# A change to a kernel

A Trainium2 kernel in raw Bass. Each change is traced through the code before it is run; then its result is given, and at the end why.

## The inputs

From the reference program:

~~~python
kernel_name = 'mk_gnn_ffn_d1_gnn_r64_172ed7'
~~~

The reference program's inputs, by name, type and shape:

~~~text
x: float32 [128, 768]
src: int32 [4096]
dst: int32 [4096]
L0_gnn_W1: float32 [768, 6144]
L0_gnn_a_src1: float32 [8, 768]
L0_gnn_a_dst1: float32 [8, 768]
L0_gnn_b1: float32 [6144]
L0_gnn_W2: float32 [6144, 768]
L0_gnn_a_src2: float32 [1, 768]
L0_gnn_a_dst2: float32 [1, 768]
L0_gnn_b2: float32 [768]
L0_ffn_Wg: float32 [768, 8]
L0_ffn_bg: float32 [8]
L0_ffn_W1: float32 [8, 768, 3072]
L0_ffn_b1: float32 [8, 3072]
L0_ffn_W2: float32 [8, 3072, 768]
L0_ffn_b2: float32 [8, 768]
L0_ffn_Wv: float32 [768]
L0_ffn_bv: float32 []
L0_ffn_Wm: float32 [768]
L0_ffn_bm: float32 []
L0_ffn_Wo: float32 [2, 768]
L0_ffn_bo: float32 [768]
L0_ffn_bk_scale: float32 []
~~~

## The kernel

This version passes the check below. Parts that the changes do not touch are left out, as marked.

~~~python
import concourse.bass as bass
from concourse import mybir
from contextlib import ExitStack
P = 128
N = 128
D = 768
HEADS = 8
EDGES = 4096
EXPERTS = 8
HID = 3072
KT = D // P
HB = D // 2
QU = HID // D
CAP = 64
# ... lines 15 to 18 left out
KEEP = 12
# ... lines 20 to 25 left out
CH = N // CL
BACK = 32
CP = BACK + CH
GC = 4
# ... lines 30 to 36 stand in the diff
CHUNKS = KT
DOWN = 2 * QU
LOADS = CHUNKS + DOWN
# ... lines 40 to 42 left out
def gnn_moe_kernel(nc, x, src, dst, gw1, gas1, gad1, gb1, gw2, gas2, gad2, gb2,
                   wg, bg, w1, b1, w2, b2, wv, bv, wm, bm, wo, bo, bks, out):
    f32, f32r, bf16, i32 = mybir.dt.float32, mybir.dt.float32r, mybir.dt.bfloat16, mybir.dt.int32
    ALU, ACT = mybir.AluOpType, mybir.ActivationFunctionType
    AX = mybir.AxisListType.X
    V, S, G, T = nc.vector, nc.scalar, nc.gpsimd, nc.tensor
    ctx = ExitStack()
    with ctx:
        ctx.enter_context(nc.allow_non_contiguous_dma(reason="the gate's columns, 768 words each"))
        def sem(name):
            return ctx.enter_context(nc.semaphore(name))
        base = (nc.sbuf_base + 31) // 32 * 32
        ctx.enter_context(nc.sbuf_tensor("slab", [P, (nc.sbuf_usable_end - base - 64) // 4], f32))
        top = [base]
# ... lines 57 to 61 left out
        def place(name, shape, dt=f32):
            t = nc.alloc_sbuf_tensor_at(name, shape, dt, offset=top[0])
            top[0] += size(shape, dt)
            return t
        def region(tenants):
            first, end, got = top[0], top[0], []
            for tensors in tenants:
                top[0] = first
                got += [place(*t) for t in tensors]
                end = max(end, top[0])
            top[0] = end
            return got
        moe_base = top[0]
# ... lines 75 to 77 left out
        src_hot, dst_hot, early_rows, eluT, _ = region([
            [("src_hot", [P, 8, P], bf16), ("dst_hot", [P, 8, P], bf16), ("early_rows", [1, 3, 2, D])],
            [("eluT", [P, (HEADS - 1) * KT, P]), ("gap", [P, D])]])
        first_slot = top[0]
        place("ring", [P, RING, 3, D])
        slot, row = 3 * D * 4, D * 4
        at_ring = first_slot - moe_base
        at_elu = at_ring - HEADS * row
        slots = [nc.alloc_sbuf_tensor_at(f"slot{i}", [P, 3, D], f32, offset=first_slot + i * slot)
                 for i in range(RING)]
        chunk_at = (HEADS * row, (HEADS + 4) * row, 0, 4 * row, at_elu + 3 * row, at_elu + 7 * row)
        lower_at = tuple(at_ring + i * slot for i in (5, 6, 7, 8, 1, 2, 3, 4))
        chunks = [nc.alloc_sbuf_tensor_at(f"chunk{i}", [P, HID], f32, offset=moe_base + at)
                  for i, at in enumerate(chunk_at)]
        lowers = [nc.alloc_sbuf_tensor_at(f"lower{i}", [P, 3, D], f32, offset=moe_base + at)
# ... lines 93 to 107 stand in the diff
              ("cf_th", [CP, CL + 1, 2]), ("cf_q", [CP, 3, CL, 2]), ("cf_r", [CP, CL]), ("cf_a", [CP, CL, 2]),
              ("cf_d", [CH, CL, 2]), ("cf_c", [CH, CL, 2]), ("cf_g", [CH, CL, 2]), ("cf_e", [CH, CL]),
              ("cf_f", [P, CL, 2]), ("cf_pre", [2, GC, GC, 4, 4]), ("cf_px", [2, GC, 4, 2, 4]),
# ... lines 111 to 117 stand in the diff
             ("free_i", [P, P], i32),
             ("edges_i", [P, 2, EDGES // P], i32), ("edges_f", [P, 2, EDGES // P])],
            [("extra1", [P, HID])]])
        gb2_rows, stage_rows, extra0 = region([
            [("gb2_rows", [P, 2, D]), ("stage_rows", [1, 2, D])],
            [("extra0", [P, HID])]])
        x1 = place("x1", [P, D])
# ... lines 125 to 131 stand in the diff
            [("spare", [P, 3, GROUP, P]), ("h2_sb", [P, D])],
# ... lines 133 to 193 stand in the diff
        assert top[0] <= nc.sbuf_usable_end, (top[0], nc.sbuf_usable_end)
        ps = ctx.enter_context(nc.psum_tensor("ps", [P, 8, 512], f32))
        def col(i, n=1):
            return small[:, i:i + n]
        SUM, MEAN, VAR, RSTD, MX, SS, RS = 0, 1, 2, 3, 4, 12, 20
        HSUM, BASE, SHARE, SQUARES, FIRST = 36, 37, 38, 39, 41
        TOPP, VSUM, VSLOT, SCORE, VBASE, SMAX, IDX, HALFSUM = 28, 29, 30, 31, 32, 33, 34, 35
# ... lines 201 to 203 left out
        moe_in = [sem(f"moe_in{i}") for i in range(LOADS)]
        lead_in = [sem(f"lead_in{i}") for i in range(LOADS)]
        second_in = [sem(f"second_in{i}") for i in range(LOADS)]
        up_done = sem("up_done")
        used = sem("used")
# ... lines 209 to 211 left out
        end_rows_in, end_spread = sem("end_rows_in"), sem("end_spread")
# ... lines 213 to 215 left out
        iota_done, pool_ones = sem("iota_done"), sem("pool_ones")
        dve_step = sem("dve_step")
        consts = sem("consts")
# ... lines 219 to 225 stand in the diff
        alpha_used = sem("alpha_used")
        att_scores, att_shift, att_exp = sem("att_scores"), sem("att_shift"), sem("att_exp")
        att_prob, att_turned, att_ready = sem("att_prob"), sem("att_turned"), sem("att_ready")
# ... lines 229 to 232 left out
        mean2_ready, squares, base_ready = sem("mean2_ready"), sem("squares"), sem("base_ready")
        base_half, out2_sum, first_hot, first_rank = sem("base_half"), sem("out2_sum"), sem("first_hot"), sem("first_rank")
        logit_done, gate_in, gate_exp = sem("logit_done"), sem("gate_in"), sem("gate_exp")
        onehot_ready, rank_done, hot_T_ready = sem("onehot_ready"), sem("rank_done"), sem("hot_T_ready")
# ... lines 237 to 247 left out
        first_dot, top_ready, hot_turned = sem("first_dot"), sem("top_ready"), sem("hot_turned")
# ... lines 249 to 254 left out
        def used_after(r):
            return GNN_HALVES + LOADS * r
# ... lines 257 to 260 left out
        def _(sp):
            def gnn_half(n):
# ... lines 263 to 265 left out
                else:
                    at = (unit - HEADS) * D + half * 3 * P
                    rows_ = gw2[at:at + 3 * P, :]
                return rows_.rearrange("(k p) c -> p k c", p=P)
            def load_small():
# ... lines 271 to 286 stand in the diff
                if i < CHUNKS:
                    sp.dma_start(upper_homes[i][:, :], w1[e, i * P:(i + 1) * P, :]).then_inc(landed[i], 16)
                else:
                    u, b = (i - CHUNKS) // 2, (i - CHUNKS) % 2
# ... lines 291 to 300 stand in the diff
                if n == 0:
                    for k in range(3):
                        sp.dma_start(slots[0][:, k, :], gnn_half(0)[:, k, :]).then_inc(first_in[k], 16)
                else:
                    sp.dma_start(slots[n % RING][:, :, :], gnn_half(n)).then_inc(gnn_in[n % RING], 16)
                if n == 1:
                    for j, vectors in enumerate((gas1, gad1)):
                        sp.dma_start(early_rows[0:1, :, j, :], vectors[0:EARLY, :].unsqueeze(0)).then_inc(early_in, 16)
                if n == 5:
                    load_small()
                if n == 22:
                    sp.wait_ge(spread, HEADS + 1)
                    sp.wait_ge(bias_done, 1)
                    sp.wait_ge(hot_ready, 4)
                    load(1, 1, 1, second_in, chunks_2nd, lowers_2nd)
                if n == 23:
                    sp.wait_ge(alpha_used, HEADS // 2)
                    sp.wait_ge(agg_done, HEADS)
                    load(0, 0, 2, lead_in, chunks, lowers)
                if n == 24:
                    sp.wait_ge(alpha_used, HEADS)
                    load(0, 0, 0, lead_in, chunks, lowers)
                if n == 25:
                    sp.wait_ge(x_based, 1)
                    load(1, 1, 0, second_in, chunks_2nd, lowers_2nd)
                if n == 29:
                    sp.wait_ge(used, 2 * HEADS + 6)
                    load(0, 0, 1, lead_in, chunks, lowers)
            for i, consumed in ((6, 24), (7, 25), (3, 25), (8, 26), (9, 27), (5, 28), (10, 29), (4, 30), (11, 30),
                                (12, 32), (13, 32)):
                sp.wait_ge(used, consumed)
# ... lines 332 to 344 stand in the diff
            rounds = sp.value_load(route[0:1, 0:1], min_val=ROUNDS, max_val=ROUNDS + 1)
            expert = sp.value_load(route[0:1, 1:2], min_val=0, max_val=EXPERTS - 1)
            with sp.If(rounds > ROUNDS):
                load_round(ROUNDS, expert)
            sp.end_ifs()
            sp.wait_ge(final_ready, 1)
            sp.dma_start(out, xc[:, :]).then_inc(out_done, 16)
            sp.wait_ge(out_done, 16)
        @block.gpsimd
        def _(pool):
# ... lines 355 to 358 left out
            G.iota(part_i[:, :], pattern=[[0, 1]], base=0, channel_multiplier=1).then_inc(iota_done, 1)
            G.memset(half_pow[:, :], -0.5).then_inc(pool_ones, 1)
# ... lines 361 to 363 left out
            def fetch(i, landed):
                for j in range(2):
                    pool.dma_start(places[i][:, j, :], pairs[i][j]).then_inc(landed, 16)
# ... lines 367 to 370 left out
            G.tensor_tensor(col(RSTD), col(VAR), half_pow[:, :], ALU.pow).then_inc(rstd_ready, 1)
            pool.wait_ge(early_in, 32)
            def spread_pair(i):
# ... lines 374 to 384 left out
                for later_pair in following:
                    if later_pair < len(pairs):
                        pool.wait_ge(spread, i + 1)
                        if later_pair == HEADS + 1:
                            pool.wait_ge(used, 2 * HEADS)
# ... lines 390 to 393 left out
            pool.wait_ge(var_ready, 2)
            G.tensor_tensor(col(RSTD), col(VAR), half_pow[:, :], ALU.pow).then_inc(rstd_ready, 1)
            pool.wait_ge(used, used_after(1) + LOADS)
# ... lines 397 to 402 stand in the diff
            pool.wait_ge(cf_init, 2)
            for at in range(2):
                for row, sign in ((0, 1.0), (1, 1.0), (2, -1.0), (3, -1.0)):
                    first = 4 * row + 2 * at + row % 2
# ... lines 407 to 413 stand in the diff
            pool.wait_ge(end_spread, 1)
            pool.wait_ge(minus_ready, 1)
            G.tensor_tensor(wo_rows[:, 1, :], wo_rows[:, 1, :], minus_bk[:, :].to_broadcast([P, D]),
                            ALU.mult).then_inc(rows_scaled, 1)
        @block.scalar
        def _(act):
            act.dma_start(edges_i[:, 0, :], src.rearrange("(p j) -> p j", p=P)).then_inc(edges_in, 16)
            act.dma_start(edges_i[:, 1, :], dst.rearrange("(p j) -> p j", p=P)).then_inc(edges_in, 16)
            S.preload_act_table(ACT.Exp)
            act.wait_ge(x_in, 16)
            S.activation(xc[:, HB:D], x_sb[:, HB:D], ACT.Identity, accum_out=col(HALFSUM)).then_inc(half_summed, 1)
            def take_head(h):
                act.wait_ge(used, 2 * (h + 1))
                b = 2 * (h % 2)
                S.activation(blocks(h_sb[:, h, :]), ps[:, b:b + 2, 0:HB], ACT.Identity,
                             scale=col(RSTD)).then_inc(h_ready, 1)
            def exponents(a, n):
                act.wait_ge(att_shift, a + 1)
                S.activation(att_p[:, 0:n, :], att_e[:, 0:n, :], ACT.Exp).then_inc(att_exp, 1)
            def elu_exponent(k):
                act.wait_ge(elu_in, k + 1)
                S.activation(elu_e[:, k % 2, :, :], elu_e[:, k % 2, :, :], ACT.Exp).then_inc(elu_exp, 1)
# ... lines 436 to 455 left out
            act.wait_ge(used, GNN_HALVES)
            act.wait_ge(dots2_done, 2)
            S.activation(blocks(h2_sb[:, :]), ps[:, 0:2, 0:HB], ACT.Identity, accum_out=col(HSUM)).then_inc(h2_ready, 1)
            act.wait_ge(att_shift, 3)
            S.activation(att_p[:, 0, :], att_e[:, 0, :], ACT.Exp, bias=col(MX), scale=-1.0).then_inc(att_exp, 1)
            act.wait_ge(mean2_ready, 1)
            S.activation(x1[:, HB:D], x1[:, HB:D], ACT.Identity, bias=col(MEAN)).then_inc(base_half, 1)
            act.wait_ge(x1_half, 1)
            S.activation(xc[:, 0:HB], x1[:, 0:HB], ACT.Square, scale=D ** -0.5, accum_out=col(SQUARES)).then_inc(squares, 1)
            act.wait_ge(xT_done, 3)
            S.copy(xT[:, 0:3, :].rearrange("p k t -> p (k t)"), ps[:, 5, 0:HB]).then_inc(xT_first, 1)
            act.wait_ge(xT_done, 4)
            S.copy(xT[:, 3:KT, :].rearrange("p k t -> p (k t)"), ps[:, 6, 0:HB]).then_inc(xT_second, 1)
            for i, (first, end, bank) in enumerate(((0, 1, 5), (1, 3, 3))):
                act.wait_ge(first_gather, i + 1)
                S.copy(gathered[:, first:end, :].rearrange("p k j -> p (k j)"),
                       ps[:, bank, 0:(end - first) * CAP]).then_inc(first_gathered, 1)
            act.wait_ge(gate_in, 1)
            S.activation(prob[:, :], prob[:, :], ACT.Exp)
            S.activation(col(SCORE), logit[:, EXPERTS:EXPERTS + 1], ACT.Exp, scale=-1.0).then_inc(gate_exp, 1)
            act.wait_ge(first_gather, 3)
            S.copy(gathered[:, 3:KT, :].rearrange("p k j -> p (k j)"), ps[:, 5, 0:3 * CAP]).then_inc(first_gathered, 1)
            S.preload_act_table(ACT.Gelu_apprx_tanh)
            def round_(r, first=False):
                def take_upper(s):
                    act.wait_ge(up_done, 3 * r + s + 1)
                    S.copy(upper[:, s * BANK:(s + 1) * BANK], ps[:, s, 0:BANK]).then_inc(upper_ready, 1)
                def gelu(q):
                    act.wait_ge(biased_ready, QU * r + q + 1)
                    S.activation(hidden[:, q, :, :, :], hidden[:, q, :, :, :],
                                 ACT.Gelu_apprx_tanh).then_inc(gelu_done, 1)
                def turn_place():
                    act.wait_ge(place_turned, r + 1)
                    S.copy(place_T[:, :], ps[:, 5, HB:512]).then_inc(place_T_ready, 1)
                if not first:
# ... lines 491 to 493 left out
                    take_upper(s)
                for q in range(QU):
                    gelu(q)
# ... lines 497 to 503 stand in the diff
            round_(0, first=True)
            act.wait_ge(route_ready, 1)
            rounds = act.value_load(route[0:1, 0:1], min_val=ROUNDS, max_val=ROUNDS + 1)
            with act.Fori(1, rounds) as r:
# ... lines 508 to 513 stand in the diff
        def _(dve):
            steps = [0]
            def step(ins):
                steps[0] += 1
                ins.then_inc(dve_step, 1)
                dve.wait_ge(dve_step, steps[0])
# ... lines 520 to 532 stand in the diff
                V.tensor_scalar(col(MEAN), col(SUM), col(HALFSUM), 1.0 / D, ALU.add, ALU.mult).then_inc(mean_ready, 1)
                dve.wait_ge(mean_ready, i)
            def normalise(source, i):
                V.tensor_scalar(xc[:, :], source[:, :], col(MEAN), None, ALU.subtract).then_inc(xc_ready, 1)
                dve.wait_ge(xc_ready, i)
                step(V.tensor_tensor_reduce(out=xn[:, :], in0=xc[:, :], in1=xc[:, :], scale=1.0, scalar=0.0,
                                            op0=ALU.mult, op1=ALU.add, accum_out=col(SS)))
                V.tensor_scalar(col(VAR), col(SS), 1.0 / D, EPS, ALU.mult, ALU.add).then_inc(var_ready, 1)
            def take_xT():
                dve.wait_ge(mean_spread, 1)
                step(V.tensor_copy(mean_row[:, :], ps[:, 4, 0:P]))
                for half in range(2):
                    dve.wait_ge(xT_done, half + 1)
                    V.tensor_tensor(xT[:, 3 * half:3 * half + 3, :],
                                    ps[:, 5 + half, 0:HB].rearrange("p (k t) -> p k t", k=3),
                                    mean_row[:, :].unsqueeze(1).to_broadcast([P, 3, P]),
                                    ALU.subtract).then_inc(xT_first, 1)
# ... lines 550 to 580 left out
            def attention(a, n, dst_alpha, turned_at):
# ... lines 582 to 589 left out
                V.tensor_tensor(e, e, col(MX, n).unsqueeze(2).to_broadcast(shape), ALU.subtract).then_inc(att_shift, 1)
# ... lines 591 to 594 left out
                V.tensor_tensor(p, p, col(RS, n).unsqueeze(2).to_broadcast(shape), ALU.mult).then_inc(att_prob, 1)
# ... lines 596 to 609 left out
            def elu_out(k):
                dve.wait_ge(elu_exp, k + 1)
                V.scalar_tensor_tensor(out=elu_part(3 * k, 3), in0=elu_e[:, k % 2, :, :], scalar=-1.0,
                                       in1=elu_y[:, k % 2, :, :], op0=ALU.add, op1=ALU.add).then_inc(elu_ready, 1)
# ... lines 614 to 654 left out
            V.scalar_tensor_tensor(out=x1[:, :], in0=x_sb[:, :], scalar=1.0, in1=gb2_rows[:, 0, :], op0=ALU.mult,
                                   op1=ALU.add, accum_out=col(SUM)).then_inc(x_based, 1)
# ... lines 657 to 674 left out
            dve.wait_ge(used, GNN_HALVES)
# ... lines 676 to 685 left out
            V.tensor_tensor_reduce(out=p, in0=p, in1=counts[:, :], scale=1.0, scalar=0.0, op0=ALU.mult,
                                   op1=ALU.add, accum_out=col(SS)).then_inc(att_prob, 1)
# ... lines 688 to 695 left out
            V.tensor_scalar(col(MEAN), ps[:, 7, 0:1], col(SHARE), col(BASE), ALU.mult,
                            ALU.add).then_inc(mean2_ready, 1)
            dve.wait_ge(mean2_ready, 1)
            step(V.tensor_scalar(x1[:, 0:HB], x1[:, 0:HB], col(MEAN), None, ALU.add))
            for b in range(2):
# ... lines 701 to 703 left out
                V.scalar_tensor_tensor(out=x1[:, b * HB:(b + 1) * HB], in0=ps[:, 2 + b, 0:HB], scalar=col(RS),
                                       in1=x1[:, b * HB:(b + 1) * HB], op0=ALU.mult,
                                       op1=ALU.add).then_inc(x1_half, 1)
            dve.wait_ge(x1_half, 2)
            V.tensor_tensor_reduce(out=xc[:, HB:D], in0=x1[:, HB:D], in1=x1[:, HB:D], scale=1.0 / D, scalar=0.0,
                                   op0=ALU.mult, op1=ALU.add, accum_out=col(SQUARES + 1)).then_inc(squares, 1)
            dve.wait_ge(squares, 2)
            V.tensor_scalar(col(VAR), col(SQUARES), col(SQUARES + 1), EPS, ALU.add, ALU.add).then_inc(var_ready, 1)
            dve.wait_ge(logit_done, 1)
            dve.wait_ge(rstd_ready, 2)
            step(V.scalar_tensor_tensor(out=logit[:, :], in0=ps[:, 7, 0:EXPERTS + 1], scalar=col(RSTD),
                                        in1=gate_b[:, :], op0=ALU.mult, op1=ALU.add))
            step(V.reduce_max(col(SMAX), logit[:, 0:EXPERTS], AX))
            V.tensor_scalar(col(FIRST), logit[:, 0:1], col(SMAX), None, ALU.is_equal).then_inc(first_hot, 1)
            V.tensor_scalar(prob[:, :], logit[:, 0:EXPERTS], col(SMAX), None, ALU.subtract).then_inc(gate_in, 1)
            dve.wait_ge(first_hot, 1)
            step(V.tensor_tensor(col(FIRST + 1), col(FIRST), col(RSTD), ALU.mult))
            dve.wait_ge(first_rank, 1)
            V.tensor_scalar(place_now[:, :], free_f[:, 0:CAP], ps[:, 6, 0:1], col(FIRST + 1), ALU.is_equal,
                            ALU.mult).then_inc(place_ready, 1)
            step(V.scalar_tensor_tensor(out=best8[:, :], in0=logit[:, 0:EXPERTS], scalar=col(SMAX), in1=e8[:, :],
                                        op0=ALU.is_equal, op1=ALU.mult))
            step(V.tensor_reduce(col(IDX), best8[:, :], AX, ALU.min))
            V.tensor_scalar(hot, e8[:, :], col(IDX), None, ALU.is_equal).then_inc(onehot_ready, 1)
# ... lines 728 to 733 stand in the diff
            step(V.tensor_tensor_reduce(out=best8[:, :], in0=over[:, :], in1=free_f[:, 0:EXPERTS], scale=1.0,
                                        scalar=0.0, op0=ALU.mult, op1=ALU.add, accum_out=route_f[:, 1:2]))
            step(V.tensor_scalar(route_f[:, 0:1], route_f[:, 0:1], float(ROUNDS), None, ALU.add))
            V.tensor_copy(route[:, :], route_f[:, :]).then_inc(route_ready, 1)
            dve.wait_ge(gate_exp, 1)
            V.reduce_sum(col(SS), prob[:, :], AX)
# ... lines 740 to 747 stand in the diff
                view = ps[:, bank, 0:HB].rearrange("p (k j) -> p k j", k=KT)
                V.tensor_copy(gathered[:, :, :], view).then_inc(gathered_ready, 1)
            dve.wait_ge(score_turned, 1)
            step(V.tensor_copy(score_row[:, 0, :], ps[0:1, 4, 0:P]))
            step(V.max(top16[:, 0:8], score_row[:, 0, :]))
            step(V.match_replace(out=score_row[:, 1, :], in_to_replace=top16[:, 0:8],
                                 in_values=score_row[:, 0, :], imm_value=-1.0))
            V.max(top16[:, 8:16], score_row[:, 1, :]).then_inc(thr_ready, 1)
            dve.wait_ge(small_in, 16 * SMALL)
            V.tensor_scalar(minus_bk[:, :], bk_c[:, :], -1.0, None, ALU.mult).then_inc(minus_ready, 1)
            step(V.tensor_tensor_reduce(out=best8[:, :], in0=over[:, :], in1=rank[:, 0:EXPERTS], scale=1.0,
                                        scalar=0.0, op0=ALU.mult, op1=ALU.add, accum_out=rank[:, 8:9]))
            step(V.tensor_scalar(rank[:, 8:9], rank[:, 8:9], -float(CAP), None, ALU.add))
# ... lines 761 to 768 stand in the diff
                V.tensor_scalar(own_step[:, :], step_mask[:, :], keep[:, :], None, ALU.mult)
            def round_(r, first=False):
                def add_bias(q):
                    dve.wait_ge(turned, QU * r + q + 1)
                    V.tensor_tensor(hidden[:, q, :, :, :],
                                    ps[:, q, 0:HB].rearrange("p (k b j) -> p k b j", k=3, b=2),
                                    b1_T[:, bass.ds(r, 1), :]
                                    .rearrange("p o (b q k) -> p q k (o b)", b=2, q=QU)[:, q]
                                    .unsqueeze(3).to_broadcast([P, 3, 2, CAP]),
# ... lines 778 to 786 stand in the diff
                add_bias(0)
                add_bias(1)
                if not first:
# ... lines 790 to 792 left out
                if first:
# ... lines 794 to 796 left out
            round_(0, first=True)
            dve.wait_ge(route_ready, 1)
# ... lines 799 to 810 stand in the diff
            dve.wait_ge(last_placed, 1)
            V.scalar_tensor_tensor(out=v_steps[:, :], in0=ps[:, 3, 0:1].to_broadcast([P, CL]), scalar=col(VBASE),
                                   in1=step_mask[:, :], op0=ALU.add, op1=ALU.mult).then_inc(v_ready, 1)
            dve.wait_ge(cf_init, 3)
            dve.wait_ge(v_turned, 1)
            step(V.tensor_scalar(cf_v[:, :], ps[0:CP, 2, 0:CL], VMAX, -VMAX, ALU.min, ALU.max))
            for i in range(CL):
                n = 4 * (CL + 1 - i)
                step(V.tensor_tensor(cf_t[:, 0:n], cf_w[:, i + 1, 4:4 + n], cf_w[:, i, 0:n], ALU.subtract))
                step(V.scalar_tensor_tensor(out=cf_w[:, i + 2, 0:n], in0=cf_w[:, i + 1, 0:n],
                                            scalar=cf_v[:, i:i + 1], in1=cf_t[:, 0:n], op0=ALU.mult, op1=ALU.add))
            V.tensor_tensor(cf_m[:, :, :].rearrange("p c (a b) -> p c a b", a=2),
                            cf_w[:, CL:CL + 2, 0:8].unsqueeze(1).to_broadcast([CP, CH, 2, 8]),
# ... lines 824 to 891 left out
            V.scalar_tensor_tensor(out=xc[:, :], in0=wo_rows[:, 1, :], scalar=feats[:, 1:2], in1=xc[:, :],
                                   op0=ALU.mult, op1=ALU.add).then_inc(final_ready, 1)
        @block.tensor
        def _(pe):
# ... lines 896 to 915 left out
            def head_up(h, halves=(0, 1)):
                if h >= 2 and 0 in halves:
                    pe.wait_ge(h_ready, h - 1)
                for half in halves:
# ... lines 920 to 931 left out
                    last.then_inc(used, 1)
# ... lines 933 to 954 left out
            def head_down(h, halves=(0, 1)):
                for half in halves:
# ... lines 957 to 965 left out
                    last.then_inc(used, 1)
            def last_head_down(h):
                for b in range(2):
                    for half in range(2):
# ... lines 970 to 977 left out
                        if b == 1:
                            last.then_inc(used, 1)
# ... lines 980 to 1070 left out
            pe.wait_ge(mean2_ready, 1)
# ... lines 1072 to 1080 left out
            T.matmul(ps[:, 6, 0:1], later[:, :], col(FIRST), start=True, stop=True).then_inc(first_rank, 1)
            stay_warm(WARM[8], 0)
            def gather(bank):
                for k in range(KT):
                    last = T.matmul(ps[:, bank, k * CAP:(k + 1) * CAP], x1[:, k * P:(k + 1) * P],
                                    place_now[:, :], start=True, stop=True)
                last.then_inc(gather_done, 1)
            def gather_first(first, end, bank):
                for k in range(first, end):
                    last = T.matmul(ps[:, bank, (k - first) * CAP:(k - first + 1) * CAP], x1[:, k * P:(k + 1) * P],
                                    place_now[:, :], start=True, stop=True)
                last.then_inc(first_gather, 1)
            pe.wait_ge(place_ready, 1)
            gather_first(0, 1, 5)
# ... lines 1095 to 1103 stand in the diff
                def landed(i):
                    if first:
                        pe.wait_ge(lead_in[i], 16)
                    elif second:
                        pe.wait_ge(second_in[i], 16)
                    else:
                        pe.wait_ge(moe_in[i], 16 * r - 16)
                def up(k):
                    landed(k)
                    for s in range(3):
                        for b in range(2):
                            at = b * WIDE + s * BANK
# ... lines 1116 to 1121 left out
                    else:
                        last.then_inc(used, 1)
                def turn_upper(q):
                    pe.wait_ge(upper_ready, 3 * r + min(q + 1, 3))
                    for k in range(3):
                        last = T.transpose(ps[:, q, k * P:(k + 1) * P], upper[:, q * HB + k:(q + 1) * HB:3],
                                           ident[:, :])
                        if q == 0 and k == 0:
                            last.then_inc(used, 1)
                    last.then_inc(turned, 1)
                def down(q):
                    pe.wait_ge(gelu_done, QU * r + q + 1)
                    for b in range(2):
                        i = 2 * q + b
                        landed(CHUNKS + i)
                        for k in range(3):
                            for c in range(2):
                                last = T.matmul(ps[c * CAP:(c + 1) * CAP, 4, 0:HB], hidden[:, q, k, b, :],
                                                lower_homes[i][:, k, c * HB:(c + 1) * HB],
                                                start=(i == 0 and k == 0), stop=(i == DOWN - 1 and k == 2))
                        last.then_inc(used, 1)
                if first:
                    pe.wait_ge(first_gathered, 1)
                    up(0)
                    gather_first(3, KT, 5)
                    pe.wait_ge(first_gathered, 2)
# ... lines 1148 to 1154 stand in the diff
                    pe.wait_ge(first_gathered, 3)
                    for k in range(3, KT):
                        up(k)
                    for q in range(QU):
                        turn_upper(q)
                    pe.wait_ge(thr_ready, 1)
                    down(0)
# ... lines 1162 to 1181 stand in the diff
                for k in range(3, KT):
                    up(k)
# ... lines 1184 to 1189 left out
                turn_upper(2)
                down(1)
# ... lines 1192 to 1208 stand in the diff
            T.matmul(ps[:, 3, 0:1], place_T[:, :], col(VSLOT), start=True, stop=True).then_inc(last_placed, 1)
            pe.wait_ge(v_ready, 1)
            T.matmul(ps[0:CP, 2, 0:CL], to_forward[:, :], v_steps[:, :], start=True, stop=False)
            T.matmul(ps[0:CP, 2, 0:CL], to_back[:, :], v_steps[:, ::-1], start=False, stop=True).then_inc(v_turned, 1)
# ... lines 1213 to 1228 stand in the diff
            pe.wait_ge(cf_ready, 2)
            T.matmul(ps[0:CP, 5, 0:4 * CH], to_chunks[:, :], cf_s[:, :, :].rearrange("p c m -> p (c m)"),
                     start=True, stop=True).then_inc(cf_moved, 1)
            pe.wait_ge(cf_ready, 3)
            T.matmul(ps[0:CH, 5, 0:2 * CL], ident[0:CP, 0:CH], cf_a[:, :, :].rearrange("p j c -> p (j c)"),
# ... lines 1234 to 1263 left out
~~~

## The check

Each version is built for the chip and then run in the instruction-level simulator with its race detector on. The run must end, and the outputs must be finite and agree with the reference within bounds. A version can fail by a data race, a semaphore race, a deadlock, NaN or inf, wrong values, a read of memory that it has not written, or a refusal by the build. The simulator fills memory that was never written with NaN and refuses most reads of bytes that still belong to an earlier tile.

## Change 1, to the kernel above

~~~diff
--- before.py
+++ after.py
@@ -30,7 +30,7 @@
 CHUNK_SCALE = 2.3 ** -CL
 GROUP = 4
 SMALL = 12
-BO_ROW = 32
+ROW_GROUP = 32
 GNN_HALVES = 2 * 2 * HEADS
 WIDE = HID // 2
 BANK = 512
@@ -93,15 +93,14 @@
                   for i, at in enumerate(lower_at)]
         assert top[0] == moe_base + MOE_BYTES
         after_moe = top[0]
-        lowers_on = [nc.alloc_sbuf_tensor_at(f"lower_on{i}", [P, 3, D], f32, offset=moe_base + chunk_at[3 + i])
-                     for i in range(3)] + lowers[0:5]
-        left = [nc.alloc_sbuf_tensor_at(f"left{i}", [P, HID], f32, offset=moe_base + lower_at[5] + i * 4 * row)
-                for i in range(2)]
-        junk = nc.alloc_sbuf_tensor_at("junk", [P, D], f32, offset=moe_base + lower_at[5] + 8 * row)
-        top[0] = moe_base + lower_at[3]
+        left = [nc.alloc_sbuf_tensor_at(f"left{i}", [P, HID], f32, offset=moe_base + lower_at[4] + i * 4 * row)
+                for i in range(3)]
+        top[0] = moe_base + lower_at[1]
         wo_rows = place("wo_rows", [P, 2, D])
         wv_row = place("wv_row", [P, D])
-        top[0] = moe_base + lower_at[4]
+        wv_half = place("wv_half", [P, HB])
+        bo_row = place("bo_row", [1, D])
+        junk = place("junk", [P, D])
         tail_tiles = [("cf_w", [CP, CL + 2, 4 * (CL + 2)]), ("cf_v", [CP, CL]), ("cf_t", [CP, 4 * (CL + 2)]),
               ("cf_m", [CP, CH, 16]), ("cf_mm", [2, CH, 16]), ("cf_s", [2, CH, 4]), ("cf_x", [2, 4, 4]),
               ("cf_n", [2, CH]), ("cf_p", [CP, CH, 4]), ("cf_b", [CP, 4]), ("cf_y", [CP, CL + 1, 2, 4]),
@@ -111,7 +110,7 @@
               ("cf_sx", [2, GC, GC - 1, 4, 4])]
         (cf_w, cf_v, cf_t, cf_m, cf_mm, cf_s, cf_x, cf_n, cf_p, cf_b, cf_y, cf_th, cf_q, cf_r, cf_a,
          cf_d, cf_c, cf_g, cf_e, cf_f, cf_pre, cf_px, cf_sx) = [place(*t) for t in tail_tiles]
-        assert top[0] <= moe_base + lower_at[4] + slot
+        assert top[0] <= moe_base + lower_at[1] + 3 * slot
         top[0] = after_moe
         (rows, gb1_rows, b1_rows, free_i, edges_i, edges_f, extra1) = region([
             [("rows", [1, 2, D]), ("gb1_rows", [2 * HEADS, HB]), ("b1_rows", [2 * QU * EXPERTS, HB]),
@@ -125,7 +124,10 @@
         xc, xT, att2_rows, upper, hidden = region([[("xc", [P, D]), ("xT", [P, KT, P])],
                                                    [("att2_rows", [P, 2, D])], [("upper", [P, WIDE])],
                                                    [("hidden", [P, QU, 3, 2, CAP])]])
-        xn, eluT_end = region([[("xn", [P, D])], [("eluT_end", [P, KT, P])]])
+        xn, eluT_end, ident_b, gb1_T, lower_extra = region([
+            [("xn", [P, D])],
+            [("eluT_end", [P, KT, P]), ("ident_b", [P, P], bf16), ("gb1_T", [P, 3, 2 * HEADS])],
+            [("lower_extra", [P, 3, D])]])
         att_e, att_p, att_T, elu_y, elu_e, spare, h2_sb, wide_i, wide, extra2 = region([
             [("att_e", [P, GROUP, P]), ("att_p", [P, GROUP, P]), ("att_T", [P, GROUP, P]),
              ("elu_y", [P, 2, 3, P]), ("elu_e", [P, 2, 3, P])],
@@ -133,61 +135,54 @@
             [("wide_i", [P, 2, P], i32), ("wide", [P, 2, P])],
             [("extra2", [P, HID])]])
         chunks_2nd = [extra0, extra1, extra2] + chunks[0:3]
-        lowers_2nd = lowers_on
-        chunks_on = left + chunks_2nd[0:4]
-        lowers_on = [nc.alloc_sbuf_tensor_at(f"lower_late{i}", [P, 3, D], f32, offset=moe_base + chunk_at[1 + i])
-                     for i in range(2)] + lowers_2nd[0:6]
+        lowers_2nd = [lower_extra] + [nc.alloc_sbuf_tensor_at(f"lower_2nd{i}", [P, 3, D], f32,
+                                                              offset=moe_base + chunk_at[3 + i])
+                                      for i in range(3)] + lowers[0:4]
+        chunks_on = left + chunks_2nd[0:3]
+        lowers_on = [nc.alloc_sbuf_tensor_at(f"lower_on{i}", [P, 3, D], f32, offset=moe_base + chunk_at[i])
+                     for i in range(3)] + lowers_2nd[0:5]
         gathered = place("gathered", [P, KT, CAP])
         place_now = place("place_now", [P, CAP])
         counts, place_T = region([[("counts", [P, P])], [("place_T", [P, P])]])
         mean_row = counts
-        part_i = place("part_i", [P, 1], i32)
         free_f = place("free_f", [P, P])
-        part_f = place("part_f", [P, 1])
         ident = place("ident", [P, P])
-        ident_b, gb1_T, hot_T = region([[("ident_b", [P, P], bf16), ("gb1_T", [P, 3, 2 * HEADS])],
-                                        [("hot_T", [EXPERTS, P])]])
-        later = place("later", [P, P])
-        slot_no = place("slot_no", [P, 2, CAP])
-        wv_half = place("wv_half", [P, HB])
-        ones = place("ones", [P, P])
+        later, hot_T = region([[("later", [P, P])], [("hot_T", [P, P])]])
         b1_T = place("b1_T", [P, EXPERTS + 1, QU * KT])
-        b1_over, score_row, y_sb = region([[("b1_over", [P, EXPERTS, QU * KT]), ("score_row", [1, 2, P])],
+        b1_over, score_row, y_sb = region([[("b1_over", [P, EXPERTS, QU * KT])], [("score_row", [1, 2, P])],
                                            [("y_sb", [P, HB])]])
-        b2_sb = place("b2_sb", [BO_ROW + 1, D])
+        b2_sb = place("b2_sb", [P, D // 4])
         gate_w = place("gate_w", [P, KT, EXPERTS + 1])
         gate_b = place("gate_b", [P, EXPERTS + 1])
         bv_c = place("bv_c", [P, 1])
         bk_c = place("bk_c", [P, 1])
-        minus_bk = place("minus_bk", [P, 1])
-        half_pow = place("half_pow", [P, 1])
         alpha = place("alpha", [P, 2, HEADS])
-        alpha2 = place("alpha2", [P, 2, 2])
         small = place("small", [P, 64])
+        minus_bk, half_pow, keep, part_f, ones = (small[:, i:i + 1] for i in range(45, 50))
+        logit = small[:, 50:51 + EXPERTS]
+        alpha2 = small[:, 60:64].rearrange("p (a b) -> p a b", a=2)
+        more = place("more", [P, EXPERTS + 12])
+        rank = more[:, 0:EXPERTS + 2]
+        shifted = more[:, EXPERTS + 2:EXPERTS + 6]
+        direction = more[0:CP, EXPERTS + 6:EXPERTS + 8]
+        route_f, feats = more[:, EXPERTS + 8:EXPERTS + 10], more[:, EXPERTS + 10:EXPERTS + 12]
+        whole = place("whole", [P, 8], i32)
+        part_i, route, shifted_i = whole[:, 0:1], whole[:, 1:3], whole[:, 3:7]
         e8 = place("e8", [P, EXPERTS])
-        logit = place("logit", [P, EXPERTS + 1])
         prob = place("prob", [P, EXPERTS])
         hot_tile = place("hot", [P, EXPERTS])
         hot = hot_tile[:, :]
-        hot_top = place("hot_top", [P, EXPERTS])
+        hot_top = place("hot_top", [P, ROW_GROUP])
         mask_bias, place_top = region([[("mask_bias", [P, P])], [("place_top", [P, P])]])
         best8 = place("best8", [P, EXPERTS])
-        rank = place("rank", [P, EXPERTS + 2])
         over = place("over", [P, EXPERTS])
-        route_f = place("route_f", [P, 2])
-        route = place("route", [P, 2], i32)
         top16 = place("top16", [1, 16])
-        keep = place("keep", [P, 1])
-        feats = place("feats", [P, 2])
-        shifted_i = place("shifted_i", [P, 4], i32)
-        shifted = place("shifted", [P, 4])
         to_forward = place("to_forward", [P, CP])
         to_back = place("to_back", [P, CP])
         step_mask = place("step_mask", [P, CL])
         own_step = place("own_step", [P, CL])
         v_steps = place("v_steps", [P, CL])
         own_chunk = place("own_chunk", [CP, CH])
-        direction = place("direction", [CP, 2])
         to_chunks = place("to_chunks", [2, CP])
         turn_back = place("turn_back", [CP, CH])
         to_nodes = place("to_nodes", [CH, P])
@@ -219,7 +214,7 @@
         var_ready, rstd_ready = sem("var_ready"), sem("rstd_ready")
         xc_ready, xT_done = sem("xc_ready"), sem("xT_done")
         xT_first, xT_second = sem("xT_first"), sem("xT_second")
-        full_ready = sem("full_ready")
+        full_ready, wv_ready = sem("full_ready"), sem("wv_ready")
         hot_ready, hot_used = sem("hot_ready"), sem("hot_used")
         bias_done, bias_ready = sem("bias_done"), sem("bias_ready")
         h_ready = sem("h_ready")
@@ -271,16 +266,14 @@
                 for target, view in (
                         (gb1_rows[:, :], gb1.rearrange("(g c) -> g c", c=HB)),
                         (b1_rows[:, :], b1.rearrange("e (g c) -> (e g) c", c=HB)),
-                        (b2_sb[0:EXPERTS, :], b2),
-                    (b2_sb[BO_ROW:BO_ROW + 1, :], bo),
+                        *((b2_sb[g * ROW_GROUP:g * ROW_GROUP + EXPERTS, :], b2[:, g * D // 4:(g + 1) * D // 4])
+                          for g in range(4)),
                         (gate_w[:, :, 0:EXPERTS], wg.rearrange("(k p) e -> p k e", p=P)),
                         (gate_w[:, :, EXPERTS:EXPERTS + 1], wm.rearrange("(k p) e -> p k e", p=P)),
                         (gate_b[:, 0:EXPERTS], bg.to_broadcast([P, EXPERTS])),
                         (gate_b[:, EXPERTS:EXPERTS + 1], bm.to_broadcast([P, 1])),
                         (bv_c[:, :], bv.to_broadcast([P, 1])),
-                        (bk_c[:, :], bks.to_broadcast([P, 1])),
-                        (wv_half[0:CAP, :], wv[:, 0:HB].to_broadcast([CAP, HB])),
-                        (wv_half[CAP:P, :], wv[:, HB:D].to_broadcast([CAP, HB]))):
+                        (bk_c[:, :], bks.to_broadcast([P, 1]))):
                     sp.dma_start(target, view).then_inc(small_in, 16)
             sp.dma_start(x_sb[:, :], x).then_inc(x_in, 16)
             def load(r, e, i, landed, upper_homes, lower_homes):
@@ -291,10 +284,10 @@
                     at = b * WIDE + u * HB
                     view = w2[e, at:at + HB, :].rearrange("(p k) c -> p k c", p=P)
                     sp.dma_start(lower_homes[i - CHUNKS][:, :, :], view).then_inc(landed[i], 16)
-            def load_round(r, e, landed=moe_in, upper_homes=chunks_on, lower_homes=lowers_on, first=0):
+            def load_round(r, e, first=0):
                 for i in range(first, LOADS):
                     sp.wait_ge(used, used_after(r - 1) + i + 1 - first)
-                    load(r, e, i, landed, upper_homes, lower_homes)
+                    load(r, e, i, moe_in, chunks_on, lowers_on)
             for n in range(GNN_HALVES):
                 if n >= RING:
                     sp.wait_ge(used, n - RING + 1)
@@ -332,13 +325,17 @@
                 if i == 3:
                     sp.wait_ge(agg_done, 2 * HEADS)
                 load(0, 0, i, lead_in, chunks, lowers)
+            sp.wait_ge(used, GNN_HALVES)
+            load(1, 1, CHUNKS, second_in, chunks_2nd, lowers_2nd)
             sp.wait_ge(out2_done, 2)
             load(1, 1, 2, second_in, chunks_2nd, lowers_2nd)
-            load_round(1, 1, second_in, chunks_2nd, lowers_2nd, first=3)
-            for i in range(2):
-                sp.wait_ge(used, used_after(1) - 1 + i)
+            for k, i in enumerate((3, 4, 5, 7, 8, 9, 10, 11, 12, 13)):
+                sp.wait_ge(used, used_after(0) + k + 1)
+                load(1, 1, i, second_in, chunks_2nd, lowers_2nd)
+            for i in range(3):
+                sp.wait_ge(used, used_after(0) + 12 + i)
                 load(2, 2, i, moe_in, chunks_on, lowers_on)
-            load_round(2, 2, first=2)
+            load_round(2, 2, first=3)
             with sp.Fori(3, ROUNDS) as r:
                 load_round(r, r)
             sp.wait_ge(route_ready, 1)
@@ -397,6 +394,7 @@
             for j in range(2):
                 pool.dma_start(wo_rows[0:1, j, :], wo[j:j + 1, :]).then_inc(end_rows_in, 16)
             pool.dma_start(wv_row[0:1, :], wv).then_inc(end_rows_in, 16)
+            pool.dma_start(bo_row[0:1, :], bo).then_inc(end_rows_in, 16)
             G.memset(cf_w[:, 0:2, :], 0.0).then_inc(cf_init, 1)
             G.memset(cf_s[:, 0, :], 0.0).then_inc(cf_init, 1)
             G.memset(cf_d[:, :, 1], -1.0)
@@ -407,7 +405,7 @@
                     G.memset(cf_w[:, at, first::16], sign)
             G.memset(cf_s[:, 0, 0:1], 1.0 / FAR)
             G.memset(cf_s[:, 0, 2:3], 1.0).then_inc(cf_init, 1)
-            pool.wait_ge(end_rows_in, 48)
+            pool.wait_ge(end_rows_in, 64)
             G.partition_broadcast(wo_rows[:, :, :].rearrange("p a c -> p (a c)"),
                                   wo_rows[0:1, :, :].rearrange("p a c -> p (a c)")).then_inc(end_spread, 1)
             G.partition_broadcast(wv_row[:, :], wv_row[0:1, :]).then_inc(end_spread, 1)
@@ -497,7 +495,7 @@
                 if first:
                     turn_place()
                     act.wait_ge(hot_turned, 1)
-                    S.copy(hot_T[:, :], ps[0:EXPERTS, 7, 0:P]).then_inc(hot_T_ready, 1)
+                    S.copy(hot_T[:, :], ps[:, 7, 0:P]).then_inc(hot_T_ready, 1)
             def take_y(n):
                 act.wait_ge(used, used_after(n))
                 S.copy(y_sb[:, :], ps[:, 4, 0:HB]).then_inc(y_ready, 1)
@@ -508,6 +506,9 @@
                 round_(r)
             act.wait_ge(end_spread, 1)
             S.activation(wo_rows[:, 0, :], wo_rows[:, 0, :], ACT.Identity, scale=bk_c[:, :]).then_inc(rows_scaled, 1)
+            act.wait_ge(end_spread, 2)
+            S.copy(wv_half[0:CAP, :], wv_row[0:CAP, 0:HB])
+            S.copy(wv_half[CAP:P, :], wv_row[CAP:P, HB:D]).then_inc(wv_ready, 1)
             act.wait_ge(last_dot, 1)
             take_y(rounds)
         @block.vector
@@ -520,13 +521,12 @@
             dve.wait_ge(iota_done, 2)
             V.tensor_copy(free_f[:, :], free_i[:, :])
             V.memset(ones[:, :], 1.0)
-            V.memset(rank[:, EXPERTS + 1:EXPERTS + 2], 0.0)
+            V.memset(rank[:, EXPERTS + 1:EXPERTS + 2], -1.0)
+            V.memset(hot_top[:, :], 0.0)
             step(V.tensor_copy(part_f[:, :], part_i[:, :]))
             V.tensor_scalar(later[:, :], free_f[:, :], part_f[:, :], None, ALU.is_gt)
             V.tensor_scalar(ident_b[:, :], free_f[:, :], part_f[:, :], None, ALU.is_equal)
             V.tensor_scalar(e8[:, :], free_f[:, 0:EXPERTS], -float(EXPERTS), None, ALU.add)
-            for copy in range(2):
-                V.tensor_scalar(slot_no[:, copy, :], free_f[:, 0:CAP], 1.0, None, ALU.add)
             V.tensor_scalar(ident[:, :], free_f[:, :], part_f[:, :], None, ALU.is_equal).then_inc(consts, 1)
             dve.wait_ge(consts, 1)
             def take_mean(i):
@@ -728,6 +728,7 @@
             dve.wait_ge(rank_done, 1)
             step(V.scalar_tensor_tensor(out=rank[:, 0:EXPERTS], in0=ps[:, 7, 16:24], scalar=1.0, in1=hot,
                                         op0=ALU.add, op1=ALU.mult))
+            step(V.tensor_scalar(rank[:, 0:EXPERTS], rank[:, 0:EXPERTS], -1.0, None, ALU.add))
             dve.wait_ge(rank_done, 2)
             step(V.tensor_scalar(over[:, :], ps[:, 6, 16:24], float(CAP), None, ALU.is_gt))
             V.reduce_sum(route_f[:, 0:1], over[:, :], AX)
@@ -740,8 +741,9 @@
             step(V.tensor_scalar(col(SCORE), col(SCORE), 1.0, None, ALU.add))
             V.reciprocal(col(SCORE), col(SCORE)).then_inc(score_ready, 1)
             step(V.reciprocal(col(TOPP), col(SS)))
-            V.tensor_scalar(hot_top[:, :], hot, col(TOPP), None, ALU.mult)
-            V.tensor_scalar(place_top[:, :], slot_no[:, :, :].rearrange("p a j -> p (a j)"), rank[:, 0:1],
+            two_slots = free_f[:, 0:CAP].unsqueeze(1).to_broadcast([P, 2, CAP])
+            V.tensor_scalar(hot_top[:, 0:EXPERTS], hot, col(TOPP), None, ALU.mult)
+            V.tensor_scalar(place_top[:, :].rearrange("p (a j) -> p a j", a=2), two_slots, rank[:, 0:1],
                             col(TOPP), ALU.is_equal, ALU.mult).then_inc(top_ready, 1)
             def take_gathered(r_done, bank):
                 dve.wait_ge(gather_done, r_done)
@@ -761,8 +763,6 @@
             step(V.tensor_tensor(b1_over[:, :, :], b1_T[:, 0:EXPERTS, :],
                                  over[:, :].unsqueeze(2).to_broadcast([P, EXPERTS, QU * KT]), ALU.mult))
             step(V.reduce_sum(b1_T[:, EXPERTS, :], b1_over[:, :, :].rearrange("p e j -> p j e"), AX))
-            dve.wait_ge(mean2_ready, 1)
-            V.tensor_scalar(xn[:, :], x1[:, :], col(MEAN), None, ALU.subtract).then_inc(full_ready, 1)
             def take_threshold():
                 dve.wait_ge(thr_done, 1)
                 step(V.tensor_scalar(keep[:, :], col(SCORE), ps[:, 3, HB:HB + 1], None, ALU.is_ge))
@@ -778,9 +778,9 @@
                                     ALU.add).then_inc(biased_ready, 1)
                 def next_place():
                     dve.wait_ge(place_turned, r + 1)
-                    V.tensor_scalar(place_top[:, :], slot_no[:, :, :].rearrange("p a j -> p (a j)"),
+                    V.tensor_scalar(place_top[:, :].rearrange("p (a j) -> p a j", a=2), two_slots,
                                     rank[:, bass.ds(r + 1, 1)], col(TOPP), ALU.is_equal, ALU.mult)
-                    V.tensor_scalar(place_now[:, :], slot_no[:, 0, :], rank[:, bass.ds(r + 1, 1)], col(RSTD),
+                    V.tensor_scalar(place_now[:, :], free_f[:, 0:CAP], rank[:, bass.ds(r + 1, 1)], col(RSTD),
                                     ALU.is_equal, ALU.mult).then_inc(place_ready, 1)
                 if not first:
                     next_place()
@@ -799,12 +799,14 @@
             rounds = dve.value_load(route[0:1, 0:1], min_val=ROUNDS, max_val=ROUNDS + 1)
             with dve.Fori(1, rounds) as r:
                 round_(r)
+            V.tensor_scalar(x1[:, :], x1[:, :], col(MEAN), None, ALU.subtract).then_inc(full_ready, 1)
             dve.wait_ge(end_spread, 2)
             V.tensor_tensor_reduce(out=blocks(junk[:, :]), in0=ps[:, 6:8, 0:HB], in1=blocks(wv_row[:, :]),
                                    scale=1.0, scalar=0.0, op0=ALU.mult, op1=ALU.add,
                                    accum_out=col(VSUM)).then_inc(first_dot, 1)
             dve.wait_ge(first_dot, 1)
             V.tensor_scalar(col(VBASE), col(VSUM), bv_c[:, :], None, ALU.add)
+            dve.wait_ge(wv_ready, 1)
             dve.wait_ge(used, used_after(rounds))
             V.tensor_tensor_reduce(out=xc[:, 0:HB], in0=ps[:, 4, 0:HB], in1=wv_half[:, :], scale=1.0,
                                    scalar=0.0, op0=ALU.mult, op1=ALU.add, accum_out=col(VSLOT)).then_inc(last_dot, 1)
@@ -1095,9 +1097,11 @@
             gather_first(1, 3, 3)
             def first_ffn():
                 pe.wait_ge(hot_T_ready, 1)
-                for b in range(2):
-                    T.matmul(ps[:, 6 + b, 0:HB], hot_T[:, :], b2_sb[0:EXPERTS, b * HB:(b + 1) * HB],
-                             start=True, stop=True)
+                for g in range(4):
+                    own = slice(g * ROW_GROUP, g * ROW_GROUP + EXPERTS)
+                    at = g % 2 * (HB // 2)
+                    T.matmul(ps[:, 6 + g // 2, at:at + HB // 2], hot_T[own, :], b2_sb[own, :], start=False, stop=True,
+                             skip_group_check=True)
             def round_(r, first=False, second=False):
                 upper_homes, lower_homes = ((chunks, lowers) if first else (chunks_2nd, lowers_2nd) if second
                                             else (chunks_on, lowers_on))
@@ -1148,7 +1152,7 @@
                     up(1)
                     pe.wait_ge(onehot_ready, 1)
                     T.matmul(ps[:, 7, 16:24], later[:, :], hot, start=True, stop=True).then_inc(rank_done, 1)
-                    T.matmul(ps[:, 6, 16:24], ones[:, :], hot, start=True, stop=True).then_inc(rank_done, 1)
+                    T.matmul(ps[:, 6, 16:24], ones[:, :].to_broadcast([P, P]), hot, start=True, stop=True).then_inc(rank_done, 1)
                     up(2)
                     pe.wait_ge(score_ready, 1)
                     T.matmul(ps[0:1, 4, 0:P], col(SCORE), ident[:, :], start=True, stop=True).then_inc(score_turned, 1)
@@ -1162,20 +1166,21 @@
                     pe.wait_ge(top_ready, 1)
                     T.transpose(ps[:, 5, HB:512], place_top[:, :], ident[:, :]).then_inc(place_turned, 1)
                     down(1)
-                    T.matmul(ps[0:EXPERTS, 7, 0:P], hot_top[:, :], ident[:, :], start=True,
-                             stop=True).then_inc(hot_turned, 1)
                     pe.wait_ge(place_ready, 2)
                     pe.wait_ge(place_T_ready, 1)
                     gather(5)
-                    first_ffn()
                     down(2)
                     down(3)
-                    T.matmul(ps[:, 3, HB:HB + 1], ones[0:1, :], top16[0:1, KEEP - 1:KEEP], start=True,
+                    T.matmul(ps[:, 3, HB:HB + 1], ones[0:1, :].to_broadcast([1, P]), top16[0:1, KEEP - 1:KEEP], start=True,
                              stop=True).then_inc(thr_done, 1)
+                    for g in range(4):
+                        last = T.matmul(ps[g * ROW_GROUP:(g + 1) * ROW_GROUP, 7, 0:P], hot_top[:, :], ident[:, :],
+                                        start=True, stop=True)
+                    last.then_inc(hot_turned, 1)
                     return
                 pe.wait_ge(gathered_ready, r)
                 up(0)
-                scatter(r)
+                scatter(r, second)
                 up(1)
                 up(2)
                 T.transpose(ps[:, 5, HB:512], place_top[:, :], ident[:, :]).then_inc(place_turned, 1)
@@ -1192,17 +1197,18 @@
                 turn_upper(3)
                 down(2)
                 down(3)
-            def scatter(n):
+            def scatter(n, first=False):
                 pe.wait_ge(y_ready, n)
                 for b in range(2):
                     last = T.matmul(ps[:, 6 + b, 0:HB], place_T[b * CAP:(b + 1) * CAP, :],
-                                    y_sb[b * CAP:(b + 1) * CAP, :], start=False, stop=True,
+                                    y_sb[b * CAP:(b + 1) * CAP, :], start=first, stop=True,
                                     skip_group_check=True)
                 last.then_inc(scattered, 1)
             round_(0, first=True)
             pe.wait_ge(route_ready, 1)
             rounds = pe.value_load(route[0:1, 0:1], min_val=ROUNDS, max_val=ROUNDS + 1)
             round_(1, second=True)
+            first_ffn()
             with pe.Fori(2, rounds) as r:
                 round_(r)
             pe.wait_ge(last_dot, 1)
@@ -1213,16 +1219,17 @@
             pe.wait_ge(first_dot, 1)
             pe.wait_ge(full_ready, 1)
             for b in range(2):
-                T.matmul(ps[:, 6 + b, 0:HB], ident[:, :], xn[:, b * HB:(b + 1) * HB], start=False, stop=True,
+                T.matmul(ps[:, 6 + b, 0:HB], ident[:, :], x1[:, b * HB:(b + 1) * HB], start=False, stop=True,
                          skip_group_check=True)
             scatter(rounds)
             stay_warm(WARM[10], 0)
             pe.wait_ge(cf_ready, 1)
             T.matmul(ps[0:2, 5, 0:16 * CH], direction[:, :], cf_m[:, :, :].rearrange("p c m -> p (c m)"),
                      start=True, stop=True).then_inc(cf_moved, 1)
+            pe.wait_ge(end_rows_in, 64)
             for b in range(2):
-                last = T.matmul(ps[:, 6 + b, 0:HB], bk_c[BO_ROW:BO_ROW + 1, 0:1].to_broadcast([1, P]),
-                                b2_sb[BO_ROW:BO_ROW + 1, b * HB:(b + 1) * HB], start=False, stop=True,
+                last = T.matmul(ps[:, 6 + b, 0:HB], bk_c[0:1, 0:1].to_broadcast([1, P]),
+                                bo_row[0:1, b * HB:(b + 1) * HB], start=False, stop=True,
                                 skip_group_check=True)
             last.then_inc(bias_added, 1)
             stay_warm(WARM[11], 0)
~~~

### Trace

1. Hunks in order.
   - Names: `BO_ROW` becomes `ROW_GROUP`, still 32.
   - Ring area: `left` becomes three chunks at slot 1. `wo_rows`, `wv_row`, `wv_half`, `bo_row`, `junk` and the `cf_` tiles go to slots 6 to 8.
   - Regions: `lower_extra` shares with `xn`, `eluT_end`, `ident_b` and `gb1_T`. The homes of rounds 1 and up change.
   - Small tiles: many become views of `small`, `more` and `whole`. `hot_T` shares with `later`, `score_row` with `b1_over` and `y_sb`. `b2_sb` is quartered.
   - Semaphore: `wv_ready` is new.
   - SP: small loads, then the round 1 and 2 schedules.
   - Pool: `bo_row` load, count 64.
   - Act: `hot_T` copy of 128 rows, `wv_half` copies.
   - DVE: ranks become zero-based, `slot_no` goes, and x1 is centred in place after the rounds.
   - PE: `first_ffn` moves after round 1, `hot_turned` moves, `scatter` gets a start flag, and the final matmuls read x1 and `bo_row`.

2. Small loads. The list is gb1, b1, four quarters of b2, two for `gate_w`, two for `gate_b`, bv and bk, which makes 12. `SMALL = 12` and `dve.wait_ge(small_in, 16 * SMALL)` agree. Quarter g covers partitions 32g to 32g+7 and 192 columns, and `b2_sb` is [128, 192].

3. Round 1 homes. Do the loads overwrite live data?
   - `used` rises by 14 a round: six for chunks, the last of them on `turn_upper(0)`, then eight for `down`.
   - k=0, i=3 waits for +1 and writes `chunks[0]`, last read by `up(0)`.
   - k=3, i=7 waits for +4 and writes the bytes of chunk 3.
   - k=6, i=10 waits for +7 and writes `lowers[0]`, the first down home.
   - k=9, i=13 waits for +10 and writes `lowers[3]`.
   - Loads 0, 1, 2 and 6 come earlier, so each of the 14 semaphores gets its 16. Every wait matches the last reader.

4. Round 2. `left` spans slots 1 to 4, twelve rows.
   - left0 covers slot 1 and a row of slot 2 (`lowers[4]`, `lowers[5]`), so +12 is needed and +12 is waited for. left1 ends in slot 3 and waits for +13. left2 reaches slot 4 and waits for +14.
   - With `first=3`, i=3 waits for `used_after(1) + 1` (extra0), i=6 for +4 (chunk 0 bytes, home 3 of round 1), i=9 for +7 (`lower_extra`) and i=13 for +11 (slot 5, down home 4).
   - Round 3 onward reuses its own homes with i+1. The gate `16 * r - 16` is 16 at r=2 and is met.

5. `lower_extra` after `sp.wait_ge(used, GNN_HALVES)`. PE has finished the GNN matmuls, so `eluT_end` is free. The old late write of `xn` is gone, and its PE reader now takes x1. DVE's lines 676 to 685 after that same count are left out, so any scratch use of `xn` there is unseen. `ident_b` starts behind `eluT_end` at 3072 bytes, past `xn`, so those two do not overlap.

6. The tail. Slots 6 to 8 are `lowers[1:4]`, read last as down homes 5 to 7 of round 1. Pool waits for `used_after(1) + LOADS`, the end of round 1, and no later load targets these slots. In bytes, 6144 + 3072 + 1536 + 3072 + 3072 = 16896 of 27648, leaving 10752. The `cf_` tiles fitted in 9216 before.

7. Space overall.
   - The shared region grows from 3072 to 9216, so +6144.
   - Back come `slot_no` 512, `wv_half` 1536, `ones` 512, the `ident_b` region 512, `b2_sb` 2304 and `score_row` 256. `hot_top` takes 96.
   - The packed small tiles give about 384, if sizes round to 32.
   - The net is about +224 bytes. The base of `MOE_BYTES` and the usable end are not printed, so the assert cannot be evaluated; this stays a small risk.

8. Views. `small` columns 45 to 49, 50 to 58 and 60 to 63 lie above `FIRST + 1` = 42. `more` holds 10+4+2+2+2 = 20 columns, and `whole` uses 7 of 8. `ones` is written by the memset before `consts`. Its printed matmul uses broadcast it to [P, P] or [1, P], the form `bk_c` already had.

9. Ranks. Slots now run 0 to 63. Hot entries become the count minus one-based offset, 0 upward; the others are 0 - 1 = -1 and match nothing. Overflow: with one expert over, a hot token gives rank - 64, from 0 up, and the others give -65. With none over, the value is -64. The idle column is -1. At most one expert can exceed 64 of 128 tokens. The new subtraction is a `step`, so readers see it.

10. `hot_T` and bank 7. `hot_top` is [128, 32] with zeros beyond column 7, and four matmuls fill the four quadrants. Columns 16:24 of bank 7 were read by DVE before `top_ready`, for which PE waited. The act copy comes before `take_y(1)` in act's strict FIFO, so `scatter(1)` behind `y_ready` cannot overwrite bank 7 early. The `later` bytes had their last printed PE read in the rank matmul, long before.

11. Accumulation. `scatter(1)` starts banks 6 and 7 over 0:384 and sets the bits. `first_ffn` then adds with `start=False` in halves of 192, and later scatters add. Does it collide with itself? Row groups 0 and 1 both write bank 6, and 2 and 3 both write bank 7. The Trainium skill's PSUM page says different row tiles may not access one bank × quadrant at the same time, and measured an error on the chip. This is the sharpest doubt. These are instructions of one engine, whose matmuls start and complete in program order, and they address disjoint columns. Whether the simulator models overlapping row tiles is not shown, so this counts as risk.

12. `score_row` against `b1_over`. The second `V.max` reads `score_row` before DVE writes `b1_over`, with completed `step` instructions between. `y_sb` is written after round 0's downs, which depend on the biases DVE computed after reducing `b1_over`.

13. x1 in place. DVE writes it after its loop. PE's last gather reads x1 during the last round. The body's `gather_done` wait is in lines left out, but `take_gathered` carries it. PE reads the centred x1 only after `full_ready`.

14. Ends. `wv_half` copies keep partitions 0:64 and 64:128. Act waits for `end_spread` 2, and DVE waits for `wv_ready` before the last dot. Act needs nothing from that dot before the copies, so no cycle forms. `bo_row` and `bk_c[0:1]` both sit on partition 0 behind `end_rows_in` 64, which four DMAs reach.

15. Weighing. No certain fault appears in the printed lines. The doubts rank as the row-tile writes in `first_ffn`, then the unseen scratch use of `xn`, then the 224 bytes. The riskiest new access is the early load into `lower_extra`, closed by `sp.wait_ge(used, GNN_HALVES)` as far as printed. The forecast is a pass.

Verdict before the run: it passes the check (chance of passing: 66 in 100).

### Result

The version failed with a data race.

~~~text
PsumBankConflict: PSUM bank conflict (core 0): PE WRITE(ps) and the earlier PE WRITE(ps) both use PSUM bank 6, partitions 0-31, and nothing orders them: the earlier instruction is PE instruction #572 and engine PE is only synchronized with PE instructions through #547. PSUM collision: two Tensor Engine matmuls from different row tiles (stationary operands at SBUF partitions 0 and 32, tiling mode 32x128) write the same PSUM bank quadrant (partitions 0-127 and 0-127) without ordering. The PE array runs different row tiles of one tiling mode concurrently; on trn2 this is NRT error 1004 (PSUM_COLLISION) at 4 or more fp32 columns per matmul and silently wrong sums at 1-2 columns.
Prior Instruction I-2224 :  PE Matmult wait:S[hot_T_ready]>=1 out=[dt.float32@ps_set+3072:[[4096, 128], [1, 192]]] in=[dt.float32@b2_sb_161_set:[[192, 8], [1, 192]], dt.float32@hot_T_156_set:[[128, 8], [1, 128]]] start_tensor_calc=False stop_tensor_calc=True tile_size=(32, 128) tile_position=(0, 0) 
Current Instruction I-2225 :  PE Matmult out=[dt.float32@ps_set+3264:[[4096, 128], [1, 192]]] in=[dt.float32@b2_sb_161_set+6144:[[192, 8], [1, 192]], dt.float32@hot_T_156_set+4096:[[128, 8], [1, 128]]] start_tensor_calc=False stop_tensor_calc=True tile_size=(32, 128) tile_position=(32, 0) 
~~~

## Trying a fix

Step 11 found it: PE's `first_ffn` matmuls g=0 and g=1, row tiles 0 and 32, write bank 6 unordered; g=2 and g=3 repeat this in bank 7. Program order does not suffice. The repair issues one tile per bank, waits for both, then issues the others.

~~~diff
--- before.py
+++ after.py
@@ -215,5 +215,5 @@
         xc_ready, xT_done = sem("xc_ready"), sem("xT_done")
         xT_first, xT_second = sem("xT_first"), sem("xT_second")
-        full_ready, wv_ready = sem("full_ready"), sem("wv_ready")
+        full_ready, wv_ready, ffn_half = sem("full_ready"), sem("wv_ready"), sem("ffn_half")
         hot_ready, hot_used = sem("hot_ready"), sem("hot_used")
         bias_done, bias_ready = sem("bias_done"), sem("bias_ready")
@@ -1098,9 +1098,13 @@
             def first_ffn():
                 pe.wait_ge(hot_T_ready, 1)
-                for g in range(4):
+                for g in (0, 2, 1, 3):
+                    if g == 1:
+                        pe.wait_ge(ffn_half, 2)
                     own = slice(g * ROW_GROUP, g * ROW_GROUP + EXPERTS)
                     at = g % 2 * (HB // 2)
-                    T.matmul(ps[:, 6 + g // 2, at:at + HB // 2], hot_T[own, :], b2_sb[own, :], start=False, stop=True,
-                             skip_group_check=True)
+                    last = T.matmul(ps[:, 6 + g // 2, at:at + HB // 2], hot_T[own, :], b2_sb[own, :], start=False,
+                                    stop=True, skip_group_check=True)
+                    if g in (0, 2):
+                        last.then_inc(ffn_half, 1)
             def round_(r, first=False, second=False):
                 upper_homes, lower_homes = ((chunks, lowers) if first else (chunks_2nd, lowers_2nd) if second
~~~

Tiles 0 and 2 write banks 6 and 7 and raise `ffn_half` to 2; only then do tiles 1 and 3 write those banks. `first_ffn` runs once, outside the loop, so the count is exact, and the columns stay disjoint. One more semaphore is used; the total is not printed. The run stopped here, so a later fault, such as in the in-place centring of x1 or the tail tiles, may still be hidden. A pass is likelier than not. Chance of passing: 77 in 100.

The patched version passed the check.

The pass confirms that the two completion waits folded into `pe.wait_ge(ffn_half, 2)` remove the conflict, for bank 6 and, by the same lines, for bank 7; the patched version was not run on a chip. This is a cure. It keeps the quartered `b2_sb` and gives up only the overlap of the first pair of matmuls with the second. `scatter` also uses two row tiles, but in separate banks, so it needs no mending.

## Why change 1 failed

The Trainium skill's PSUM page gives the deciding rule: two unordered TensorE writes from different row tiles of one tiling mode into one bank × quadrant collide, whatever their columns. Before the change both matmuls read rows from partition 0, `hot_T[:, :]` and `b2_sb[0:EXPERTS, ...]`, so they shared one row tile, and each wrote its own bank. A chip would be harmed: that page measured error 1004 at 4 or more fp32 columns, and each matmul here has 192.

The trace in hindsight. Step 11 found the place and the rule, then set them aside: "These are instructions of one engine, whose matmuls start and complete in program order, and they address disjoint columns." Neither point keeps the writes apart. The Trainium skill's TensorE page shows matmuls of different row tiles starting about 4 ns apart and running together. The operand slices, the shared `6 + g // 2` and the missing wait were all printed, so the step should have ended as a certain failure. Step 15 then wrote "No certain fault appears in the printed lines" and forecast a pass.

Step 14 is loose in placing `bk_c` behind `end_rows_in` 64: its load counts on `small_in`, which DVE waits for before it raises `full_ready`, and PE waits for `full_ready`. Step 9's phrase "count minus one-based offset" is loose; the value is (earlier tokens + 1) × hot − 1. Its "from 0 up" for the overflow slots is false as written: only hot tokens with at least 64 earlier ones reach 0, and the others of that expert get −64 to −1 and match no slot, as they should. The other two doubts, the scratch use of `xn` and the space, did not stop the patched version.

To carry over. When a matmul is split so that its stationary operand starts in different 32-partition row groups, check that no two of them in one tiling mode write the same PSUM bank and quadrant without a completion wait or an explicit drain between them; disjoint columns and one engine's program order do not help.
